# A change to a kernel

A Trainium2 kernel in raw Bass. Each change is traced through the code before it is run; then its result is given, and at the end why.

## The inputs

From the reference program:

~~~python
kernel_name = 'mk_adaln_d1_jaxref_r4_66d669'
~~~

The reference program's inputs, by name, type and shape:

~~~text
L0_attn_hidden_states: float32 [16, 512, 256]
L0_attn_Wq: float32 [256, 256]
L0_attn_bq: float32 [256]
L0_attn_Wk: float32 [256, 256]
L0_attn_bk: float32 [256]
L0_attn_Wv: float32 [256, 256]
L0_attn_bv: float32 [256]
L0_attn_dist_emb: float32 [511, 16]
L0_attn_Wo: float32 [256, 256]
L0_attn_bo: float32 [256]
L0_attn_ln_gamma: float32 [256]
L0_attn_ln_beta: float32 [256]
L0_ffn_w_router: float32 [8, 256]
L0_ffn_b_router: float32 [8]
L0_ffn_w_experts: float32 [8, 256, 256]
L0_ffn_b_experts: float32 [8, 256]
L0_c: float32 [16, 256]
L0_wmod: float32 [256, 1536]
~~~

## The kernel

This version passes the check below. Parts that the changes do not touch are left out, as marked.

~~~python
from contextlib import ExitStack
import concourse.bass as bass
from concourse import mybir
F32 = mybir.dt.float32
BF16 = mybir.dt.bfloat16
U32 = mybir.dt.uint32
ALU = mybir.AluOpType
ACT = mybir.ActivationFunctionType
P = 128
NB, S, E = 16, 512, 256
H = 16
D = E // H
M = 256
KC = E // P
TT = S // P
NE = 8
# ... lines 17 to 25 left out
GB = P // H
# ... lines 27 to 30 left out
NT = S // TB
# ... lines 32 to 34 left out
SA, CA1, GAG, GAB, SB, CB1, GB_ = range(7)
NMOD = 7
def later(engine, semaphore, value):
    if isinstance(value, int) and value <= 0:
        return
    engine.wait_ge(semaphore, value)
# ... lines 41 to 50 left out
def modulation(nc, ins, mod_d, tab_d):
    ctx = ExitStack()
    with ctx:
        def sb(name, shape, dt=F32):
            return ctx.enter_context(nc.sbuf_tensor(name, shape, dt))
        def sem(name):
            return ctx.enter_context(nc.semaphore(name))
# ... lines 58 to 87 left out
        with nc.Block() as block:
# ... lines 89 to 102 left out
            def _(act_e):
                act_e.wait_ge(loaded, 64)
                nc.scalar.activation(en[:], cT[:], ACT.Exp, scale=-1.0).then_inc(exp_done, 1)
# ... lines 106 to 114 left out
            def _(dve):
# ... lines 116 to 127 left out
                nc.vector.tensor_tensor(act[:], cT[:], rec[:], ALU.mult).then_inc(silu_done, 1)
# ... lines 129 to 135 left out
                nc.vector.tensor_tensor(parts[:, 2, :], res[:], parts[:, 1, :], ALU.subtract).then_inc(table_done, 1)
# ... lines 137 to 152 left out
                nc.vector.tensor_tensor(mod[:, GAB, :], gate[:, 0, :], beta[:], ALU.mult).then_inc(mod_done, 1)
# ... lines 154 to 160 left out
def projections(nc, ins, mod_d, h_d, qs_d, ks_d, qf_d, v_d, nb=NB):
    ctx = ExitStack()
    with ctx:
        def sb(name, shape, dt=F32):
            return ctx.enter_context(nc.sbuf_tensor(name, shape, dt))
        def ps(name, shape):
            return ctx.enter_context(nc.psum_tensor(name, shape, F32))
        def sem(name):
            return ctx.enter_context(nc.semaphore(name))
# ... lines 170 to 173 left out
        ident = sb("a_ident", [P, P])
        x = sb("a_x", [P, 2, TT, E])
        md = sb("a_mod", [P, 2, 2, E])
# ... lines 177 to 189 left out
        pT = ps("a_pT", [P, KC, S])
        pQ = ps("a_pQ", [P, 2, KC, S])
        pV = ps("a_pV", [P, TT, E])
        w_loaded = sem("a_w_loaded")
        ident_zero = sem("a_ident_zero")
        ident_done = sem("a_ident_done")
        x_loaded = [sem(f"a_x_loaded{u}") for u in range(2)]
        root_in = sem("a_root_in")
# ... lines 198 to 217 left out
        with nc.Block() as block:
            @block.sync
            def _(sp):
                for i, name in enumerate(("wq", "wk")):
                    sp.dma_start(wqk[:, i], ins[name].rearrange("(k p) n -> p k n", p=P)).then_inc(w_loaded, 16)
                    sp.dma_start(bqk[:, i], ins["b" + name[1]]).then_inc(w_loaded, 16)
                sp.dma_start(wv[:], ins["wv"].rearrange("(k p) n -> p k n", p=P)).then_inc(w_loaded, 16)
                sp.dma_start(bv[:], ins["bv"].partition_broadcast(P)).then_inc(w_loaded, 16)
                def store(pair, u):
                    b = 2 * pair + u
                    g, b8 = b // GB, b % GB
                    sp.wait_ge(h_done, b + 1)
                    sp.dma_start(h_v[b], h[:, u]).then_inc(h_stored[u], 16)
                    sp.wait_ge(vs_done, b + 1)
                    sp.dma_start(v_d[b], vs[:, u].rearrange("p h t d -> p (h t d)")).then_inc(v_stored[u], 16)
                    for i, dsts in enumerate((((qs_d, CW), (qf_d, S)), ((ks_d, CW),))):
                        sp.wait_ge(part0_done, 2 * b + i + 1)
                        sp.wait_ge(part1_done, 2 * b + i + 1)
                        sp.wait_ge(part2_done, 2 * b + i + 1)
                        for (dst, w), s, c in ((dw, s, c) for dw in dsts for s in range(3) for c in range(KC)):
                                to = dst[g, :, b8, s * D + c * (D // KC):s * D + (c + 1) * (D // KC), :, :]
                                sp.dma_start(to.rearrange("n d h w -> (d h) n w"),
                                             part[:, u, i, s, c, :].rearrange("p (n w) -> p n w", w=w)
                                             ).then_inc(q_stored[u], 16)
# ... lines 242 to 244 left out
                for u in range(2):
                    sp.wait_ge(h_stored[u], 16 * (nb // 2))
                    sp.wait_ge(v_stored[u], 16 * (nb // 2))
                    sp.wait_ge(q_stored[u], 16 * 18 * (nb // 2))
            @block.gpsimd
            def _(pool):
                def load(pair, u):
                    b = 2 * pair + u
                    later(pool, h_done, b - 1)
                    pool.dma_start(x[:, u], x_v[b]).then_inc(x_loaded[u], 16)
                    pool.dma_start(md[:, u], mod_d[b, SA:CA1 + 1, :].partition_broadcast(P)).then_inc(x_loaded[u], 16)
                load(0, 0)
                load(0, 1)
                nc.gpsimd.memset(ident[:], 0.0).then_inc(ident_zero, 1)
                pool.wait_ge(ident_zero, 1)
                nc.gpsimd.affine_select(out=ident[:], in_=ident[:], compare_op=ALU.not_equal, fill=1.0,
                                        base=0, pattern=[[-1, P]], channel_multiplier=1).then_inc(ident_done, 1)
                def modulate(pair, u):
# ... lines 263 to 266 left out
                    nc.gpsimd.tensor_tensor(h[:, u], xn[:, u], md[:, u, 1:2, :].to_broadcast([P, TT, E]),
                                            ALU.mult).then_inc(h_step, 1)
                    pool.wait_ge(h_step, b + 1)
                    nc.gpsimd.tensor_tensor(h[:, u], h[:, u], md[:, u, 0:1, :].to_broadcast([P, TT, E]),
                                            ALU.add).then_inc(h_done, 1)
# ... lines 272 to 281 left out
            def _(pe):
                pe.wait_ge(ident_done, 1)
                pe.wait_ge(w_loaded, 96)
# ... lines 285 to 311 left out
                def project(pair, u, more=True):
                    make_qk(pair, u)
                    if more:
                        turn(*((pair, 1) if u == 0 else (pair + 1, 0)))
                    make_v(pair, u)
# ... lines 317 to 325 left out
            def _(act):
                act.wait_ge(w_loaded, 96)
                def take_root(pair, u):
                    b = 2 * pair + u
                    act.wait_ge(root_in, b + 1)
                    nc.scalar.activation(root[:, u], var[:, u], ACT.Sqrt).then_inc(root_out, 1)
                def empty(pair, u):
                    b = 2 * pair + u
                    act.wait_ge(tr_done, b + 1)
                    later(act, v_done, b - 1)
                    nc.scalar.activation(hT[:, u], pT[:], ACT.Copy).then_inc(hT_done, 1)
                def split(pair, u, more=True, more_roots=True):
                    b = 2 * pair + u
                    for i in range(2):
# ... lines 340 to 342 left out
                        for c in range(KC):
                            last = nc.scalar.activation(q32[:, i, c, :], pQ[:, i, c, :], ACT.Identity,
                                                        bias=bqk[:, i, c:c + 1])
# ... lines 346 to 348 left out
                        nc.scalar.activation(part[:, u, i, 0], q32[:, i], ACT.Copy).then_inc(part0_done, 1)
                    if more:
                        empty(*((pair, 1) if u == 0 else (pair + 1, 0)))
                    for i in range(2):
# ... lines 353 to 355 left out
                        nc.scalar.activation(part[:, u, i, 1], rest[:, i], ACT.Copy).then_inc(part1_done, 1)
# ... lines 357 to 367 left out
            def _(dve):
                dve.wait_ge(w_loaded, 96)
                NSTEP = 7
                def normalise(pair, u):
# ... lines 372 to 387 left out
                    nc.vector.tensor_scalar_add(var[:, u], mv[:, u, :, 1], EPS_LN).then_inc(root_in, 1)
# ... lines 389 to 423 left out
def distances(nc, tab_d, qs_d, ks_d, r_d, ng=NG):
    ctx = ExitStack()
    with ctx:
        def sb(name, shape, dt=F32):
            return ctx.enter_context(nc.sbuf_tensor(name, shape, dt))
        def sem(name):
            return ctx.enter_context(nc.semaphore(name))
# ... lines 431 to 454 left out
        NCOL = ng * NT
# ... lines 456 to 461 left out
        with nc.Block() as block:
            @block.gpsimd
            def _(pool):
                def load_win(col, base, lc):
                    later(pool, q_units, NU * (NT * (col - 1) + lc + 1))
                    pool.dma_start(win[lc][:], tab_d[:, bass.ds(base + lc * TB, WIN)]).then_inc(win_loaded[lc], 16)
# ... lines 468 to 481 left out
                def base(col):
# ... lines 483 to 490 left out
                for tile in range(NTILE):
                    col, lc = tile // NT, tile % NT
                    more = col + 1 < NCOL
# ... lines 494 to 507 left out
            def _(pe):
# ... lines 509 to 530 left out
                def column(col, last=False):
                    for lc in range(NT):
                        more = not (last and lc == NT - 1)
# ... lines 534 to 542 left out
            def _(act):
# ... lines 544 to 549 left out
                def fill(col, lc):
                    tile = NT * col + lc
                    for n in range(NU):
# ... lines 553 to 556 left out
                        nc.scalar.activation(r[lc % 2][:, :, n * KR:(n + 1) * KR], pk[n % 2][:].rearrange("p r l -> p l r"),
                                             ACT.Copy).then_inc(k_out, 1)
# ... lines 559 to 570 left out
            def _(dve):
                def column(col, last=False):
                    for lc in range(NT):
                        tile = NT * col + lc
                        dve.wait_ge(k_out, NU * (tile + 1))
                        for n in range(NU):
                            dve.wait_ge(q_units, NU * tile + n + 1)
                            part = r[lc % 2][:, n * QL:(n + 1) * QL, :]
                            nc.vector.tensor_tensor(part, pq[n % 2][:], part, ALU.add).then_inc(q_added, 1)
                columns(dve, column)
            @block.sync
            def _(sp):
                def store(g, tile, u):
                    UP = NU // NP
                    for p in range(NP):
                        sp.wait_ge(q_added, NU * (g * NT * NT + tile) + UP * (p + 1))
                        part = TB // NP
                        to = r_d[g][tile // NT, :, bass.ds(tile % NT * TB * TB + p * part * TB, part * TB)]
                        sp.dma_start(to, r[u][:, p * part:(p + 1) * part, :].rearrange("n l r -> n (l r)")
                                     ).then_inc(r_stored[u][p], 16)
# ... lines 591 to 597 left out
def attention(nc, qf_d, ks_d, v_d, r_d, cT_d, nb=NB):
    ctx = ExitStack()
    with ctx:
        def sb(name, shape, dt=F32):
            return ctx.enter_context(nc.sbuf_tensor(name, shape, dt))
        def ps(name, shape):
            return ctx.enter_context(nc.psum_tensor(name, shape, F32))
        def sem(name):
            return ctx.enter_context(nc.semaphore(name))
        GH = 4
        CT = P // GH
        U = 2 * GH
        RR = 4
        RING = 2
# ... lines 612 to 615 left out
        ident = sb("t_ident", [P, P])
# ... lines 617 to 634 left out
        ident_done = sem("t_ident_done")
# ... lines 636 to 665 left out
        with nc.Block() as block:
            @block.gpsimd
            def _(pool):
                nc.gpsimd.memset(vx[:], 1.0).then_inc(ident_zero, 1)
                nc.gpsimd.memset(ident[:], 0.0).then_inc(ident_zero, 1)
                pool.wait_ge(ident_zero, 2)
                nc.gpsimd.affine_select(out=ident[:], in_=ident[:], compare_op=ALU.not_equal, fill=1.0,
                                        base=0, pattern=[[-1, P]], channel_multiplier=1).then_inc(ident_done, 1)
                def subtract(n, j, t):
                    pool.wait_ge(added, TT * n + t + 1)
                    nc.gpsimd.tensor_scalar(neg[:, j % RING, t, :], neg[:, j % RING, t, :],
                                            low[:, j % RING, t:t + 1], None, ALU.subtract).then_inc(pool_sub, 1)
                def copy_v(step, k):
                    G = 2 * step + k
# ... lines 680 to 682 left out
                def widen(G):
                    pool.wait_ge(inverted, G + 1)
                    later(pool, spread, G)
                    nc.gpsimd.tensor_copy(wide[:], inv[:].rearrange("p t j -> p (t j)").unsqueeze(2)
                                          .to_broadcast([P, GT, CT])).then_inc(widened, 1)
# ... lines 688 to 700 left out
            def _(sp):
# ... lines 702 to 706 left out
                def load_v(b, k):
                    G = BG * b + k
# ... lines 709 to 712 left out
                def store(b, k):
                    sp.wait_ge(scaled, BG * b + k + 1)
                    for j in range(GH):
                        row = (GH * k + j) * D
                        sp.dma_start(cT_d[b, row:row + D, :], out[j * CT:j * CT + D, k % 2, :]
                                     ).then_inc(ctx_stored[k % 2], 16)
# ... lines 719 to 728 left out
                for g in range(NG):
                    first, last = g * GB // 2, (g + 1) * GB // 2 - 1
# ... lines 731 to 742 left out
            def _(pe):
                pe.wait_ge(ident_done, 1)
# ... lines 745 to 771 left out
                def sums(G, par):
                    pe.wait_ge(emptied, G + 1)
                    later(pe, scaled, G)
                    for t in range(TT):
                        last = nc.tensor.transpose(p_i[:, t * P:(t + 1) * P], cs[:, par, t * P:(t + 1) * P], ident[:])
                    last.then_inc(summed, 1)
# ... lines 778 to 783 left out
                def head(step, j):
                    n = U * step + j
                    fixed = isinstance(n, int)
                    for t in range(TT):
                        k = TT * j + t
                        nxt = n + (t + 1) // TT
# ... lines 790 to 793 left out
                        G = 2 * step + k // GT - 1
                        if k % GT in (6, 10, 14) and (not fixed or 0 <= G < NGR):
                            weigh(G, (k // GT - 1) % 2, (k % GT - 6) // 4)
                        G = 2 * step + k // GT - 2
# ... lines 798 to 818 left out
            def _(dve):
                def add(n, j, t, step):
# ... lines 821 to 830 left out
                def invert(G):
                    dve.wait_ge(summed, G + 1)
                    sums = p_i[:].rearrange("p (t j w) -> p t j w", j=GH, w=CT)[:, :, :, D]
                    nc.vector.reciprocal(inv[:], sums).then_inc(inverted, 1)
                def scale(G, par, stores):
                    dve.wait_ge(spread, G + 1)
                    later(dve, ctx_stored[par], STORE * stores)
                    nc.vector.tensor_tensor(out[:, par, :], cs[:, par, :], p_i[:], ALU.mult).then_inc(scaled, 1)
                def head(step, j):
                    n = U * step + j
                    fixed = isinstance(n, int)
                    for t in range(TT):
# ... lines 843 to 845 left out
                        G = 2 * step + k // GT - 2
# ... lines 847 to 852 left out
            def _(act):
                def subtract(n, j, t):
                    act.wait_ge(added, TT * n + t + 1)
                    nc.scalar.activation(neg[:, j % RING, t, :], neg[:, j % RING, t, :], ACT.Identity,
                                         bias=low[:, j % RING, t:t + 1], scale=-1.0).then_inc(act_sub, 1)
                def exp(n, j, half, G):
# ... lines 859 to 862 left out
                    nc.scalar.activation(to, p_t[half][:], ACT.Exp, scale=(1.0 if half else -1.0)).then_inc(exped, 1)
                def empty(G, par):
                    act.wait_ge(weighed, TT * (G + 1))
                    later(act, scaled, G - 1)
                    nc.scalar.activation(cs[:, par, :], p_c[:], ACT.Copy).then_inc(emptied, 1)
                def head(step, j):
                    n = U * step + j
                    fixed = isinstance(n, int)
                    if not fixed or n < NH:
                        subtract(n, j, 2)
                    if not fixed or 1 <= n <= NH:
                        exp(n - 1, (j - 1) % U, 1, 2 * step + (j - 1) // GH)
                    if not fixed or n < NH:
                        subtract(n, j, 3)
                        exp(n, j, 0, 2 * step + j // GH)
                    if j % GH == GH - 1 and (not fixed or 7 <= n):
                        empty(2 * step + j // GH - 1, (j // GH - 1) % 2)
                pieces = [(qa, qf_d, run) for run in A_RUNS] + [(kb, ks_d, run) for run in B_RUNS]
                def load(b, piece):
                    u = b % 2
                    g, b8 = b // GB, b % GB
                    tensor, src, (row, stored, rows) = pieces[piece]
                    act.dma_start(tensor[row:row + rows, :, bass.ds(u * H, H), :].rearrange("r n h w -> r n (h w)"),
                                  src[g, :, b8, stored:stored + rows, :, :].rearrange("n r h w -> r n (h w)")
                                  ).then_inc(batch_loaded, 16)
                def batch(b, last=False):
                    for s in range(H // U):
                        for j in range(U):
                            head(H // U * b + s, j)
                            piece, rest = divmod(U * s + j, 2)
                            if piece < len(pieces) and not rest and not last:
                                if piece == 0:
                                    later(act, scored, TT * H * b)
                                load(b + 1, piece)
                for piece in range(len(pieces)):
                    load(0, piece)
                batch(0)
                for b in range(1, nb - 1):
                    batch(b)
                batch(nb - 1, last=True)
                for j in range(GH):
                    head(NH // U, j)
def experts(nc, ins, mod_d, h_d, cT_d, out, nb=NB):
    ctx = ExitStack()
    with ctx:
        def sb(name, shape, dt=F32):
            return ctx.enter_context(nc.sbuf_tensor(name, shape, dt))
        def ps(name, shape):
            return ctx.enter_context(nc.psum_tensor(name, shape, F32))
# ... lines 912 to 924 stand in the diff
        md = sb("e_mod", [P, 2, 4, E])
        gb = sb("e_gb", [P, 2, E])
        cT = sb("e_cT", [P, 2, KC, S])
        hb = sb("e_hb", [P, 2, TT, E])
        xb = sb("e_xb", [P, 2, TT, E])
        a = sb("e_a", [P, TT, E])
# ... lines 931 to 937 left out
        x1 = sb("e_x1", [P, 2, TT, E])
        h2 = sb("e_h2", [P, TT, E])
        h2T = sb("e_h2T", [P, 2, KC, S])
        lg = sb("e_logits", [P, TT, NE])
        best = sb("e_best", [P, TT, NE])
        at = sb("e_at", [P, TT, NE], U32)
        atf = sb("e_atf", [P, TT, NE])
# ... lines 945 to 951 stand in the diff
        y = sb("e_y", [P, 2, TT, E])
        pT = ps("e_pT", [P, KC, S])
# ... lines 954 to 966 stand in the diff
        attn_done = sem("e_attn_done")
        sums_done = sem("e_sums_done")
        a_done = sem("e_a_done")
        step = sem("e_step")
        root_in = sem("e_root_in")
        root_out = sem("e_root_out")
        x1_done = sem("e_x1_done")
        h2_done = sem("e_h2_done")
        h2_turned = sem("e_h2_turned")
        h2T_out = sem("e_h2T_out")
        routed = sem("e_routed")
        r_step = sem("e_r_step")
        mask_done = sem("e_mask_done")
        mask_turned = sem("e_mask_turned")
        mT_out = sem("e_mT_out")
        bias_done = sem("e_bias_done")
# ... lines 983 to 991 stand in the diff
        y_stored = [sem(f"e_y_stored{u}") for u in range(2)]
# ... lines 993 to 1012 stand in the diff
                    sp.dma_start(h[:, u], h_v[b]).then_inc(in_loaded[u], 16)
# ... lines 1014 to 1209 stand in the diff
                        count[0] += 1
                        instruction.then_inc(step, 1)
                        dve.wait_ge(step, NSTEP * (2 * b + i) + count[0])
                    def root_of():
                        dve.wait_ge(root_out, 2 * b + i + 1)
                    for t in range(TT):
# ... lines 1216 to 1221 left out
                    nc.vector.tensor_scalar_add(var[:], mv[:, :, 1], eps).then_inc(root_in, 1)
                    inverse_root(nc, then, inv[:], var[:], root_of, root[:], tmp[:])
                    between()
                    for t in range(TT):
                        last = nc.vector.scalar_tensor_tensor(an[:, t, :], src[:, t, :], mv[:, t, 0:1], factor,
                                                              ALU.subtract, ALU.mult)
                    then(last)
                    free()
                    for t in range(TT):
                        last = nc.vector.scalar_tensor_tensor(dst[:, t, :], an[:, t, :], inv[:, t:t + 1], term(t),
# ... lines 1232 to 1253 stand in the diff
                        instruction.then_inc(r_step, 1)
                        dve.wait_ge(r_step, 1 + 7 * b + count[0])
                    dve.wait_ge(routed, b + 1)
                    then(nc.vector.tensor_tensor(lg[:], pR, br[:].unsqueeze(1).to_broadcast([P, TT, NE]), ALU.add))
                    nc.vector.memset(tmp[:], 0.0)
                    for t in range(TT):
                        last = nc.vector.max(best[:, t, :], lg[:, t, :])
                    then(last)
                    nc.vector.memset(tmp[:], 0.0)
                    for t in range(TT):
                        last = nc.vector.max_index(at[:, t, :], best[:, t, :], lg[:, t, :])
                    then(last)
                    then(nc.vector.tensor_copy(atf[:], at[:]))
                    num = number[:].unsqueeze(1).to_broadcast([P, TT, NE])
# ... lines 1268 to 1281 stand in the diff
                            dve.wait_ge(even_step, NV * tile + n)
# ... lines 1283 to 1313 stand in the diff
    mod_d = scratch("mod_scratch", [NB, NMOD, E])
    tab_d = scratch("table_scratch", [ROWS, TAB], BF16)
    h_d = scratch("h_scratch", [NB, S, E])
    v_d = scratch("v_scratch", [NB, P, H, TT, D])
    qs_d = scratch("q_chunks_scratch", [NG, NC, GB, SD, H, CW], BF16)
    ks_d = scratch("k_chunks_scratch", [NG, NC, GB, SD, H, CW], BF16)
    qf_d = scratch("q_rows_scratch", [NG, 1, GB, SD, H, S], BF16)
    cT_d = scratch("ctx_scratch", [NB, E, S])
    r_d = [scratch(f"r{g}_scratch", [NT, P, RPITCH]) for g in range(NG)]
    modulation(nc, ins, mod_d, tab_d)
    projections(nc, ins, mod_d, h_d, qs_d, ks_d, qf_d, v_d)
    distances(nc, tab_d, qs_d, ks_d, r_d)
    attention(nc, qf_d, ks_d, v_d, r_d, cT_d)
    experts(nc, ins, mod_d, h_d, cT_d, out)
def kernel(**inputs):
# ... lines 1329 to 1336 left out
    arrays = {
# ... lines 1338 to 1341 left out
        "wv": attn("Wv"), "bv": attn("bv"), "wo": attn("Wo"), "bo": attn("bo"),
        "wr": a["L0_ffn_w_router"].T, "br": a["L0_ffn_b_router"],
        "we": a["L0_ffn_w_experts"].transpose(2, 0, 1).reshape(E, NE * E), "be": a["L0_ffn_b_experts"],
    }
    nc = bacc.Bacc("TRN2", target_bir_lowering=False, num_devices=1)
    maps, ins = {}, {}
    for name, array in arrays.items():
        array = np.ascontiguousarray(array)
        maps["in_" + name] = array
        ins[name] = nc.dram_tensor("in_" + name, array.shape, mybir.dt.from_np(array.dtype), kind="ExternalInput").ap()
    out = nc.dram_tensor("out_x", (NB, S, E), F32, kind="ExternalOutput").ap()
    program(nc, ins, out)
    return run_bass_kernel_spmd(nc, [maps], core_ids=[0]).results[0]["out_x"]
~~~

## The check

Each version is built for the chip and then run in the instruction-level simulator with its race detector on. The run must end, and the outputs must be finite and agree with the reference within bounds. A version can fail by a data race, a semaphore race, a deadlock, NaN or inf, wrong values, a read of memory that it has not written, or a refusal by the build. The simulator fills memory that was never written with NaN and refuses most reads of bytes that still belong to an earlier tile.

## Change 1, to the kernel above

~~~diff
--- before.py
+++ after.py
@@ -912,13 +912,20 @@
         def sem(name):
             return ctx.enter_context(nc.semaphore(name))
         EP = NE // 2
+        NV = EP - 1
+        SEG = 32
+        BR = 3 * SEG
         ident = sb("e_ident", [P, P])
+        identb = sb("e_identb", [P, P], BF16)
         wo = sb("e_wo", [P, KC, E])
         bo = sb("e_bo", [P, E])
         wr = sb("e_wr", [P, KC, NE])
         br = sb("e_br", [P, NE])
         we = sb("e_we", [P, KC, NE * E])
-        be = sb("e_be", [NE, E])
+        be = sb("e_be", [BR, E])
+        be_rest = sb("e_be_rest", [BR, E])
+        be_part = sb("e_be_part", [BR, 3, E], BF16)
+        bias = sb("e_bias", [BR, E], BF16)
         number = sb("e_number", [P, NE])
         h = sb("e_h", [P, 2, TT, E])
         x = sb("e_x", [P, 2, TT, E])
@@ -945,7 +952,8 @@
         first = sb("e_first", [P, TT, NE])
         second = sb("e_second", [P, TT, NE])
         mask = sb("e_mask", [P, 2, TT, NE])
-        mT = sb("e_maskT", [NE, TT, P])
+        mask3 = sb("e_mask3", [P, 2, TT, 3, SEG], BF16)
+        mT = sb("e_maskT", [BR, TT, P], BF16)
         even = sb("e_even", [P, 2, TT, E])
         odd = sb("e_odd", [P, 2, TT, E])
         last_two = sb("e_last_two", [P, 2, TT, 2, E])
@@ -954,13 +962,19 @@
         pA = ps("e_pA", [P, TT, E])
         pX = [ps(f"e_pX{i}", [P, 2, E]) for i in range(EP)]
         pR = pT[:, 0, 0:TT * NE].rearrange("p (t e) -> p t e", t=TT)
-        pM = pT[0:NE, 1, :].rearrange("e (t p) -> e t p", t=TT)
+        pM = pT[0:BR, 1, 0:S // 2].bitcast(BF16).rearrange("e (t p) -> e t p", t=TT)
         ident_zero = sem("e_ident_zero")
+        ident_step = sem("e_ident_step")
         ident_done = sem("e_ident_done")
+        be_zero = sem("e_be_zero")
+        be_loaded = sem("e_be_loaded")
+        be_step = sem("e_be_step")
+        be_done = sem("e_be_done")
+        mask_zero = sem("e_mask_zero")
         wo_loaded = sem("e_wo_loaded")
         bo_loaded = sem("e_bo_loaded")
         w_loaded = sem("e_w_loaded")
-        NW = 16 * 5
+        NW = 16 * 4
         ctx_loaded = [sem(f"e_ctx_loaded{u}") for u in range(2)]
         in_loaded = [sem(f"e_in_loaded{u}") for u in range(2)]
         gb_loaded = [sem(f"e_gb_loaded{u}") for u in range(2)]
@@ -983,9 +997,9 @@
         bias_out = sem("e_bias_out")
         x_unit = sem("e_x_unit")
         even_step = sem("e_even_step")
+        odd_first = sem("e_odd_first")
         odd_step = sem("e_odd_step")
         last_two_done = sem("e_last_two_done")
-        NV = EP - 1
         NY = 4
         y_step = sem("e_y_step")
         y_done = sem("e_y_done")
@@ -993,20 +1007,11 @@
         x_v = ins["x"].rearrange("b (p t) e -> b p t e", t=TT)
         h_v = h_d.rearrange("b (p t) e -> b p t e", t=TT)
         out_v = out.rearrange("b (p t) e -> b p t e", t=TT)
-        def batches(engine, before, each, after):
-            before()
-            for u in range(2):
-                each(0, u)
-            for pair in range(1, nb // 2 - 1):
-                for u in range(2):
-                    each(pair, u)
-            each(nb // 2 - 1, 0)
-            after()
         with nc.Block() as block:
             @block.sync
             def _(sp):
-                def load(pair, u):
-                    b = 2 * pair + u
+                def load(b):
+                    u = b % 2
                     later(sp, attn_done, b - 1)
                     sp.dma_start(cT[:, u], cT_d[b].rearrange("(k p) l -> p k l", p=P)).then_inc(ctx_loaded[u], 16)
                     later(sp, sums_done, 2 * (b - 1))
@@ -1014,196 +1019,224 @@
                     sp.dma_start(x[:, u], x_v[b]).then_inc(in_loaded[u], 16)
                     later(sp, h2_done, b - 1)
                     sp.dma_start(md[:, u], mod_d[b, GAG:CB1 + 1, :].partition_broadcast(P)).then_inc(in_loaded[u], 16)
-                def load_gate(pair, u):
-                    b = 2 * pair + u
-                    later(sp, y_done, b - 1)
-                    sp.dma_start(gb[:, u], mod_d[b, GB_, :].partition_broadcast(P)).then_inc(gb_loaded[u], 16)
                 sp.dma_start(wo[:], ins["wo"].rearrange("(k p) n -> p k n", p=P)).then_inc(wo_loaded, 16)
                 sp.dma_start(bo[:], ins["bo"].partition_broadcast(P)).then_inc(bo_loaded, 16)
-                load(0, 0)
+                load(0)
                 sp.dma_start(wr[:], ins["wr"].rearrange("(k p) n -> p k n", p=P)).then_inc(w_loaded, 16)
                 sp.dma_start(br[:], ins["br"].partition_broadcast(P)).then_inc(w_loaded, 16)
-                sp.dma_start(be[:], ins["be"]).then_inc(w_loaded, 16)
+                sp.wait_ge(be_zero, 1)
+                for s in range(3):
+                    sp.dma_start(be[s * SEG:s * SEG + NE, :], ins["be"]).then_inc(be_loaded, 16)
                 for k in range(KC):
                     sp.dma_start(we[:, k, :], ins["we"][k * P:(k + 1) * P, :]).then_inc(w_loaded, 16)
-                load(0, 1)
-                load_gate(0, 0)
-                load_gate(0, 1)
-                for pair in range(1, nb // 2):
-                    for u in range(2):
-                        load(pair, u)
-                        load_gate(pair, u)
+                load(1)
+                for u in range(2):
+                    sp.dma_start(gb[:, u], mod_d[u, GB_, :].partition_broadcast(P)).then_inc(gb_loaded[u], 16)
+                for b in range(2, nb):
+                    load(b)
             @block.gpsimd
             def _(pool):
                 nc.gpsimd.memset(ident[:], 0.0).then_inc(ident_zero, 1)
+                nc.gpsimd.memset(be[:], 0.0).then_inc(be_zero, 1)
+                nc.gpsimd.memset(mask3[:], 0.0).then_inc(mask_zero, 1)
                 pool.wait_ge(ident_zero, 1)
                 nc.gpsimd.affine_select(out=ident[:], in_=ident[:], compare_op=ALU.not_equal, fill=1.0,
-                                        base=0, pattern=[[-1, P]], channel_multiplier=1).then_inc(ident_done, 1)
+                                        base=0, pattern=[[-1, P]], channel_multiplier=1).then_inc(ident_step, 1)
+                pool.wait_ge(ident_step, 1)
+                nc.gpsimd.tensor_copy(identb[:], ident[:]).then_inc(ident_done, 1)
                 pool.wait_ge(bo_loaded, 16)
-                def sums(pair, u):
-                    b = 2 * pair + u
-                    pool.wait_ge(in_loaded[u], 48 * (pair + 1))
+                def sums(b):
+                    u = b % 2
+                    pool.wait_ge(in_loaded[u], 48 * (b // 2 + 1))
                     later(pool, a_done, b - 1)
                     later(pool, x1_done, b - 1)
-                    nc.gpsimd.tensor_tensor(hb[:, u], h[:, u], bo[:].unsqueeze(1).to_broadcast([P, TT, E]), ALU.add
-                                            ).then_inc(sums_done, 1)
-                    nc.gpsimd.tensor_tensor(xb[:, u], x[:, u], md[:, u, 1:2, :].to_broadcast([P, TT, E]), ALU.add).then_inc(sums_done, 1)
-                def finish(pair, u):
-                    b = 2 * pair + u
-                    pool.wait_ge(even_step, TT * NV * (b + 1))
-                    pool.wait_ge(odd_step, TT * NV * (b + 1))
-                    pool.wait_ge(last_two_done, TT * (b + 1))
-                    pool.wait_ge(gb_loaded[u], 16 * (pair + 1))
-                    later(pool, y_stored[u], 16 * pair)
-                    nc.gpsimd.tensor_tensor(y[:, u], even[:, u], odd[:, u], ALU.add).then_inc(y_step, 1)
+                    for t in range(TT):
+                        last = nc.gpsimd.tensor_tensor(hb[:, u, t, :], h[:, u, t, :], bo[:], ALU.add)
+                    last.then_inc(sums_done, 1)
+                    for t in range(TT):
+                        last = nc.gpsimd.tensor_tensor(xb[:, u, t, :], x[:, u, t, :], md[:, u, 1, :], ALU.add)
+                    last.then_inc(sums_done, 1)
+                def finish(b, t):
+                    u, tile = b % 2, TT * b + t
+                    pool.wait_ge(even_step, NV * (tile + 1))
+                    pool.wait_ge(odd_step, (NV - 1) * (tile + 1))
+                    pool.wait_ge(last_two_done, tile + 1)
+                    if t == 0:
+                        pool.wait_ge(gb_loaded[u], 16 * (b // 2 + 1))
+                        later(pool, y_stored[u], 16 * (b // 2))
+                    nc.gpsimd.tensor_tensor(y[:, u, t, :], even[:, u, t, :], odd[:, u, t, :], ALU.add).then_inc(y_step, 1)
                     for i in range(2):
-                        pool.wait_ge(y_step, NY * b + i + 1)
-                        nc.gpsimd.tensor_tensor(y[:, u], y[:, u], last_two[:, u, :, i, :], ALU.add).then_inc(y_step, 1)
-                    pool.wait_ge(y_step, NY * b + 3)
-                    nc.gpsimd.tensor_tensor(y[:, u], y[:, u], gb[:, u:u + 1, :].to_broadcast([P, TT, E]), ALU.mult
-                                            ).then_inc(y_step, 1)
-                    pool.wait_ge(y_step, NY * (b + 1))
-                    nc.gpsimd.tensor_tensor(y[:, u], y[:, u], x1[:, u], ALU.add).then_inc(y_done, 1)
-                    pool.wait_ge(y_done, b + 1)
+                        pool.wait_ge(y_step, NY * tile + i + 1)
+                        nc.gpsimd.tensor_tensor(y[:, u, t, :], y[:, u, t, :], last_two[:, u, t, i, :], ALU.add
+                                                ).then_inc(y_step, 1)
+                    pool.wait_ge(y_step, NY * tile + 3)
+                    nc.gpsimd.tensor_tensor(y[:, u, t, :], y[:, u, t, :], gb[:, u, :], ALU.mult).then_inc(y_step, 1)
+                    pool.wait_ge(y_step, NY * (tile + 1))
+                    nc.gpsimd.tensor_tensor(y[:, u, t, :], y[:, u, t, :], x1[:, u, t, :], ALU.add).then_inc(y_done, 1)
+                def store(b):
+                    u = b % 2
+                    pool.wait_ge(y_done, TT * (b + 1))
                     pool.dma_start(out_v[b], y[:, u]).then_inc(y_stored[u], 16)
-                def before():
-                    sums(0, 0)
-                    sums(0, 1)
-                def each(pair, u):
-                    if not isinstance(pair, int) or 2 * pair + u + 2 < nb:
-                        sums(pair + 1, u)
-                    finish(pair, u)
-                batches(pool, before, each, lambda: finish(nb // 2 - 1, 1))
+                    if b + 2 < nb:
+                        pool.dma_start(gb[:, u], mod_d[b + 2, GB_, :].partition_broadcast(P)).then_inc(gb_loaded[u], 16)
+                sums(0)
+                sums(1)
+                for b in range(nb):
+                    for t in range(TT - 1):
+                        finish(b, t)
+                    if b + 2 < nb:
+                        sums(b + 2)
+                    finish(b, TT - 1)
+                    store(b)
                 for u in range(2):
                     pool.wait_ge(y_stored[u], 16 * (nb // 2))
             @block.tensor
             def _(pe):
                 pe.wait_ge(ident_done, 1)
                 pe.wait_ge(wo_loaded, 16)
-                def project(pair, u):
-                    b = 2 * pair + u
-                    pe.wait_ge(ctx_loaded[u], 16 * (pair + 1))
-                    later(pe, bias_out, b)
+                def project(b):
+                    u = b % 2
+                    pe.wait_ge(ctx_loaded[u], 16 * (b // 2 + 1))
+                    later(pe, bias_out, b - 1)
                     for t in range(TT):
                         for k in range(KC):
                             last = nc.tensor.matmul(pA[:, t, :], cT[:, u, k, t * P:(t + 1) * P], wo[:, k, :],
                                                     start=(k == 0), stop=(k == KC - 1))
                     last.then_inc(attn_done, 1)
-                def turn_h2(pair, u):
-                    pe.wait_ge(h2_done, 2 * pair + u + 1)
-                    later(pe, mT_out, 2 * pair + u)
+                def turn_h2(b):
+                    pe.wait_ge(h2_done, b + 1)
+                    later(pe, mT_out, b)
                     for t in range(TT):
                         for c in range(KC):
                             last = nc.tensor.transpose(pT[:, c, t * P:(t + 1) * P], h2[:, t, c * P:(c + 1) * P], ident[:])
                     last.then_inc(h2_turned, 1)
-                def route(pair, u):
-                    pe.wait_ge(h2T_out, 2 * pair + u + 1)
+                def route(b):
+                    u = b % 2
+                    pe.wait_ge(h2T_out, b + 1)
                     for t in range(TT):
                         for k in range(KC):
                             last = nc.tensor.matmul(pR[:, t, :], h2T[:, u, k, t * P:(t + 1) * P], wr[:, k, :],
                                                     start=(k == 0), stop=(k == KC - 1))
                     last.then_inc(routed, 1)
-                def turn_mask(pair, u):
-                    pe.wait_ge(mask_done, 2 * pair + u + 1)
-                    for t in range(TT):
-                        last = nc.tensor.transpose(pM[:, t, :], mask[:, u, t, :], ident[:])
+                def turn_mask(b):
+                    pe.wait_ge(mask_done, b + 1)
+                    for t in range(TT):
+                        last = nc.tensor.transpose(pM[:, t, :], mask3[:, b % 2, t].rearrange("p s e -> p (s e)"), identb[:])
                     last.then_inc(mask_turned, 1)
-                def biases(pair, u):
-                    b = 2 * pair + u
+                def biases(b):
                     pe.wait_ge(mT_out, b + 1)
-                    pe.wait_ge(a_done, b + 1)
-                    for t in range(TT):
-                        last = nc.tensor.matmul(pA[:, t, :], mT[:, t, :], be[:], start=True, stop=True)
+                    pe.wait_ge(a_done, min(b + 2, nb))
+                    for t in range(TT):
+                        last = nc.tensor.matmul(pA[:, t, :], mT[:, t, :], bias[:], start=True, stop=True)
                     last.then_inc(bias_done, 1)
-                def expert(pair, u, t, first, last_n):
-                    b = 2 * pair + u
+                def expert(b, t, first, last_n):
+                    u = b % 2
                     for n in range(first, last_n):
-                        before = TT * b + t - 1
+                        before = TT * b + t
                         if n < NV:
-                            later(pe, even_step, NV * before + n + 1)
-                            later(pe, odd_step, NV * before + n + 1)
+                            later(pe, even_step, NV * (before - 1) + n + 1)
+                        if n == 0:
+                            later(pe, odd_first, before)
+                        elif n < NV:
+                            later(pe, odd_step, (NV - 1) * (before - 1) + n)
                         else:
-                            later(pe, last_two_done, before + 1)
+                            later(pe, last_two_done, before)
                         for k in range(KC):
                             last = nc.tensor.matmul(pX[n][:], h2T[:, u, k, t * P:(t + 1) * P],
                                                     we[:, k, n * 2 * E:(n + 1) * 2 * E], start=(k == 0), stop=(k == KC - 1))
                         last.then_inc(x_unit, 1)
-                def before():
-                    project(0, 0)
-                    pe.wait_ge(w_loaded, NW)
-                    turn_h2(0, 0)
-                    route(0, 0)
-                def body(pair, u, more=True):
-                    nxt = (pair, 1) if u == 0 else (pair + 1, 0)
-                    turn_mask(pair, u)
-                    expert(pair, u, 0, 0, 1)
-                    biases(pair, u)
-                    expert(pair, u, 0, 1, 2)
+                project(0)
+                pe.wait_ge(w_loaded, NW)
+                turn_h2(0)
+                route(0)
+                for b in range(nb):
+                    more = b + 1 < nb
                     if more:
-                        project(*nxt)
-                    expert(pair, u, 0, 2, EP)
-                    expert(pair, u, 1, 0, EP)
-                    expert(pair, u, 2, 0, EP)
+                        project(b + 1)
+                    turn_mask(b)
+                    expert(b, 0, 0, 1)
+                    if b == 0:
+                        pe.wait_ge(be_done, 3)
+                    biases(b)
+                    expert(b, 0, 1, EP)
+                    expert(b, 1, 0, EP)
+                    expert(b, 2, 0, EP)
                     if more:
-                        turn_h2(*nxt)
-                    expert(pair, u, 3, 0, 1)
+                        turn_h2(b + 1)
+                    expert(b, 3, 0, 1)
                     if more:
-                        route(*nxt)
-                    expert(pair, u, 3, 1, EP)
-                def each(pair, u):
-                    body(pair, u)
-                def after():
-                    body(nb // 2 - 1, 1, more=False)
-                batches(pe, before, each, after)
+                        route(b + 1)
+                    expert(b, 3, 1, EP)
             @block.scalar
             def _(act):
-                def take_root(pair, u, i):
-                    act.wait_ge(root_in, 2 * (2 * pair + u) + i + 1)
+                def take_root(b, i):
+                    act.wait_ge(root_in, 2 * b + i + 1)
                     nc.scalar.activation(root[:], var[:], ACT.Sqrt).then_inc(root_out, 1)
-                def empty(pair, u):
-                    b = 2 * pair + u
+                def empty(b):
                     act.wait_ge(h2_turned, b + 1)
                     later(act, x_unit, TT * EP * (b - 1))
-                    nc.scalar.activation(h2T[:, u], pT[:], ACT.Copy).then_inc(h2T_out, 1)
-                def take_last_two(pair, u, t):
-                    b = 2 * pair + u
+                    nc.scalar.activation(h2T[:, b % 2], pT[:], ACT.Copy).then_inc(h2T_out, 1)
+                def take_mask(b):
+                    act.wait_ge(mask_turned, b + 1)
+                    later(act, bias_done, b)
+                    nc.scalar.activation(mT[:], pM, ACT.Copy).then_inc(mT_out, 1)
+                def take_bias(b):
+                    act.wait_ge(bias_done, b + 1)
+                    nc.scalar.activation(even[:, b % 2], pA[:], ACT.Copy).then_inc(bias_out, 1)
+                def take_first_odd(b, t):
+                    u = b % 2
                     if t == 0:
-                        later(act, y_done, b - 1)
+                        later(act, y_done, TT * (b - 1))
+                    act.wait_ge(x_unit, EP * (TT * b + t) + 1)
+                    nc.scalar.activation(odd[:, u, t, :], pX[0][:, 1, :], ACT.Copy,
+                                         scale=mask[:, u, t, 1:2]).then_inc(odd_first, 1)
+                def take_last_two(b, t):
+                    u = b % 2
                     act.wait_ge(x_unit, EP * (TT * b + t + 1))
                     for i in range(2):
                         last = nc.scalar.activation(last_two[:, u, t, i, :], pX[EP - 1][:, i, :], ACT.Copy,
                                                     scale=mask[:, u, t, NE - 2 + i:NE - 1 + i])
                     last.then_inc(last_two_done, 1)
-                def body(pair, u, more=True):
-                    b = 2 * pair + u
-                    nxt = (pair, 1) if u == 0 else (pair + 1, 0)
-                    act.wait_ge(mask_turned, b + 1)
-                    later(act, bias_done, b)
-                    nc.scalar.activation(mT[:], pM, ACT.Copy).then_inc(mT_out, 1)
-                    act.wait_ge(bias_done, b + 1)
-                    later(act, y_step, NY * (b - 2) + 1)
-                    nc.scalar.activation(even[:, u], pA[:], ACT.Copy).then_inc(bias_out, 1)
+                take_root(0, 0)
+                take_root(0, 1)
+                empty(0)
+                for b in range(nb):
+                    more = b + 1 < nb
+                    take_mask(b)
+                    take_first_odd(b, 0)
                     if more:
-                        take_root(*nxt, 0)
-                    take_last_two(pair, u, 0)
-                    take_last_two(pair, u, 1)
+                        take_root(b + 1, 0)
+                    take_bias(b)
+                    take_last_two(b, 0)
+                    take_first_odd(b, 1)
                     if more:
-                        take_root(*nxt, 1)
-                    take_last_two(pair, u, 2)
+                        take_root(b + 1, 1)
+                    take_last_two(b, 1)
+                    take_first_odd(b, 2)
+                    take_last_two(b, 2)
                     if more:
-                        empty(*nxt)
-                    take_last_two(pair, u, 3)
-                def before():
-                    take_root(0, 0, 0)
-                    take_root(0, 0, 1)
-                    empty(0, 0)
-                batches(act, before, body, lambda: body(nb // 2 - 1, 1, more=False))
+                        empty(b + 1)
+                    take_first_odd(b, 3)
+                    take_last_two(b, 3)
             @block.vector
             def _(dve):
                 NSTEP = 8
                 for e in range(NE):
                     last = nc.vector.memset(number[:, e:e + 1], float(e))
                 last.then_inc(r_step, 1)
+                def split_biases():
+                    dve.wait_ge(be_loaded, 48)
+                    nc.vector.tensor_copy(be_part[:, 0], be[:]).then_inc(be_step, 1)
+                    dve.wait_ge(be_step, 1)
+                    nc.vector.tensor_tensor(be_rest[:], be[:], be_part[:, 0], ALU.subtract).then_inc(be_step, 1)
+                    dve.wait_ge(be_step, 2)
+                    nc.vector.tensor_copy(be_part[:, 1], be_rest[:]).then_inc(be_step, 1)
+                    dve.wait_ge(be_step, 3)
+                    nc.vector.tensor_tensor(be_part[:, 2], be_rest[:], be_part[:, 1], ALU.subtract).then_inc(be_step, 1)
+                    dve.wait_ge(be_step, 4)
+                    for s in range(3):
+                        rows = slice(s * SEG, (s + 1) * SEG)
+                        nc.vector.tensor_copy(bias[rows, :], be_part[rows, s]).then_inc(be_done, 1)
                 def normalise(src, factor, term, dst, eps, b, i, free, between=lambda: None):
                     count = [0]
                     def then(instruction):
@@ -1232,22 +1265,22 @@
                                                               ALU.mult, ALU.add)
                     assert count[0] == NSTEP
                     return last
-                def attn_norm(pair, u, between=lambda: None):
-                    b = 2 * pair + u
+                def attn_norm(b, between=lambda: None):
+                    u = b % 2
                     dve.wait_ge(attn_done, b + 1)
                     dve.wait_ge(sums_done, 2 * (b + 1))
                     later(dve, h2_done, b)
                     nc.vector.tensor_tensor(a[:], pA[:], hb[:, u], ALU.add).then_inc(a_done, 1)
                     dve.wait_ge(a_done, b + 1)
                     normalise(a, md[:, u, 0, :], lambda t: xb[:, u, t, :], x1[:, u], EPS_ATTN, b, 0,
-                              lambda: later(dve, y_done, b - 1), between).then_inc(x1_done, 1)
-                def x1_norm(pair, u):
-                    b = 2 * pair + u
+                              lambda: later(dve, y_done, TT * (b - 1)), between).then_inc(x1_done, 1)
+                def x1_norm(b, between=lambda: None):
+                    u = b % 2
                     dve.wait_ge(x1_done, b + 1)
                     normalise(x1[:, u], md[:, u, 3, :], lambda t: md[:, u, 2, :], h2, EPS_LN, b, 1,
-                              lambda: later(dve, h2_turned, b)).then_inc(h2_done, 1)
-                def route(pair, u):
-                    b = 2 * pair + u
+                              lambda: later(dve, h2_turned, b), between).then_inc(h2_done, 1)
+                def route(b):
+                    u = b % 2
                     count = [0]
                     def then(instruction):
                         count[0] += 1
@@ -1268,14 +1301,13 @@
                     then(nc.vector.tensor_tensor(first[:], num, atf[:, :, 0:1].to_broadcast([P, TT, NE]), ALU.is_equal))
                     then(nc.vector.tensor_tensor(second[:], num, atf[:, :, 1:2].to_broadcast([P, TT, NE]), ALU.is_equal))
                     then(nc.vector.tensor_tensor(mask[:, u], first[:], second[:], ALU.add))
-                    dve.sem_inc(mask_done, 1)
-                def combine(pair, u, t, first=0, last_n=NV):
-                    b = 2 * pair + u
+                    nc.vector.tensor_copy(mask3[:, u, :, :, 0:NE], mask[:, u].unsqueeze(2).to_broadcast([P, TT, 3, NE])
+                                          ).then_inc(mask_done, 1)
+                def combine(b, t, first=0, last_n=NV):
+                    u, tile = b % 2, TT * b + t
                     if t == 0 and first == 0:
                         dve.wait_ge(bias_out, b + 1)
-                        later(dve, y_step, NY * (b - 2) + 1)
                     for n in range(first, last_n):
-                        tile = TT * b + t
                         dve.wait_ge(x_unit, EP * tile + n + 1)
                         m = mask[:, u, t, :]
                         if n:
@@ -1283,31 +1315,31 @@
                         nc.vector.scalar_tensor_tensor(even[:, u, t, :], pX[n][:, 0, :], m[:, 2 * n:2 * n + 1],
                                                        even[:, u, t, :], ALU.mult, ALU.add).then_inc(even_step, 1)
                         if n:
-                            dve.wait_ge(odd_step, NV * tile + n)
+                            if n == 1:
+                                dve.wait_ge(odd_first, tile + 1)
+                            else:
+                                dve.wait_ge(odd_step, (NV - 1) * tile + n - 1)
                             nc.vector.scalar_tensor_tensor(odd[:, u, t, :], pX[n][:, 1, :], m[:, 2 * n + 1:2 * n + 2],
                                                            odd[:, u, t, :], ALU.mult, ALU.add).then_inc(odd_step, 1)
-                        else:
-                            nc.vector.tensor_scalar(odd[:, u, t, :], pX[n][:, 1, :], m[:, 1:2], None, ALU.mult
-                                                    ).then_inc(odd_step, 1)
-                def before():
-                    attn_norm(0, 0)
-                    x1_norm(0, 0)
-                    dve.wait_ge(w_loaded, NW)
-                    route(0, 0)
-                def each(pair, u):
-                    nxt = (pair, 1) if u == 0 else (pair + 1, 0)
-                    combine(pair, u, 0, 0, 2)
-                    attn_norm(*nxt, lambda: combine(pair, u, 0, 2, NV))
-                    combine(pair, u, 1)
-                    x1_norm(*nxt)
-                    combine(pair, u, 2)
-                    combine(pair, u, 3, 0, 1)
-                    route(*nxt)
-                    combine(pair, u, 3, 1, NV)
-                def after():
-                    for t in range(TT):
-                        combine(nb // 2 - 1, 1, t)
-                batches(dve, before, each, after)
+                attn_norm(0)
+                x1_norm(0)
+                dve.wait_ge(w_loaded, NW)
+                dve.wait_ge(mask_zero, 1)
+                route(0)
+                split_biases()
+                for b in range(nb):
+                    more = b + 1 < nb
+                    if more:
+                        attn_norm(b + 1, lambda: combine(b, 0))
+                        x1_norm(b + 1, lambda: combine(b, 1))
+                    else:
+                        combine(b, 0)
+                        combine(b, 1)
+                    combine(b, 2)
+                    combine(b, 3, 0, 1)
+                    if more:
+                        route(b + 1)
+                    combine(b, 3, 1, NV)
 def program(nc, ins, out):
     def scratch(name, shape, dt=F32):
         return nc.dram_tensor(name, shape, dt, kind="Internal").ap()
~~~

### Trace

1. The diff by hunk:
   - Declarations: `NV`, `SEG`=32, `BR`=96. New `identb`, `be_rest`, `be_part`, `bias`, `mask3`. `be` grows to 96 rows. `mT` and `pM` become bf16 on 96 partitions. New semaphores, and `NW` drops to 64.
   - SP: `load(b)`; `be` loaded three times; only the first two `gb` loads stay here.
   - Pool: extra memsets and `identb`; sums and finish per tile; `store` reloads `gb`.
   - PE: `project(b + 1)` moves before `turn_mask(b)` and `biases(b)`; bf16 mask turn and bias matmul; waits on `odd_first`.
   - ACT: `take_first_odd` is new, and the order changes.
   - DVE: `split_biases`, the copy to `mask3`, `odd` only for n=1,2, and two `between` calls.

2. Load counts. `w_loaded` gets `wr`, `br` and two `we` pieces, 4*16=64=`NW`. `be_loaded` gets three DMAs, and `be_loaded, 48` means all of them landed. They follow `be_zero`, so rows 8..31 of each segment are zero. These counts agree.

3. Bias arithmetic. `be_part[:, 0]` = bf16(be), the rest is split again, and part 2 is the remainder. `be_step` waits 1,2,3,4 separate each write from its reader. `bias[rows, :]` takes part s on partitions 32s..32s+31, the same partitions in source and destination. `mask3[p,t,s,e]` turns to row 32s+e, so the 96-row product is mask times the sum of the three parts. Columns e≥8 are zero by the Pool memset, and `mask_zero` precedes `route(0)`. `be_done, 3` is waited by PE before the first use. The values hold to about fp32.

4. Legality. `pM` is 256 fp32 columns seen as 512 bf16, or 4 tiles of 128, inside one bank. The Trainium skill's PSUM page says a transpose writes its input dtype uncast, and that 2-byte pairs land properly with unit step and even aligned runs; a run here is 128 elements at 256-byte offsets. Input [128,96] with the bf16 identity gives [96,128]. ACT may read bf16 from PSUM. The `mask3` copy has three free dimensions on each side. Pool touches only SBUF. SBUF growth is about 4 KiB on a kernel whose printed tensors sum to roughly 150 KiB, so no sum is needed.

5. Does `pA` survive the new order? `project(b+1)` waits `bias_out` ≥ b, so ACT has read `biases(b-1)`. `biases(b)` waits `a_done` ≥ min(b+2,16), so DVE has read `project(b+1)`. Trips: b=0 waits 2, b=7 waits 9, b=15 waits 16. Each wait matches its producer.

6. Is there a cycle? Batch b: PE runs `project(b+1)`, `turn_mask(b)`, `expert(b,0,0,1)`. ACT runs `take_mask` and `take_first_odd(b,0)`, then `take_root(b+1,0)`, which needs DVE statistics after `a_done`; DVE needs `attn_done` b+2 and `sums_done` 2(b+2). Pool issued `sums(b+1)` before `finish(b-1,3)`, or at the start for b=0, and of the finishes of batch b-1 it needs only `finish(b-1,0..2)`. The root returns before `take_bias`, and PE's `biases(b)` needs only `mT_out` and `a_done`. DVE then enters `combine(b,0)` with `bias_out` coming. `take_first_odd(b,1)` needs `expert(b,1,0)`, which needs `combine(b,0)`, earlier on DVE than `x1_norm(b+1)`. That norm's root follows on ACT, then `combine(b,1)`, `h2_done`, `turn_h2(b+1)`, `empty(b+1)`, `route(b+1)`. Every edge points backwards. At b=15 the roots, empty and norms are all skipped by `more`.

7. Expert counts at tile T. n=0 waits `even_step` 3(T-1)+1 and `odd_first` T. n=1 waits 3(T-1)+2 and `odd_step` 2(T-1)+1. n=2 waits 3(T-1)+3 and 2(T-1)+2. n=3 waits `last_two_done` T. T=0 gives nothing positive; T=1 gives 1/1, 2/1, 3/2, 1; T=63 gives 187/63 for n=0. DVE makes exactly two `odd_step` per tile, and n=1 waits `odd_first` T+1 before reading ACT's bytes. Finish waits 3(T+1) and 2(T+1), which match.

8. The removed waits on `y_step` guarded `even[:, u]` against Pool's read of batch b-2. Does anything replace them? `take_first_odd(b,0)` waits `y_done` ≥ 4(b-1), which covers all tiles of batch b-2, and `take_bias(b)` and `take_last_two(b,0)` follow it on ACT. DVE writes `even` and `odd` only after `bias_out` and `odd_first`. For b=2 the wait is 4. The removal is covered, `odd` and `last_two` included.

9. `gb`. Pool reloads `gb[:, u]` after `y_done` ≥ 4(b+1), past the last multiply. `gb_loaded[u]` had already been waited at 16*(b//2+1), so the increments do not overlap. `y` is rewritten only after `y_stored[u]` ≥ 16*(b//2). `x1[:, u]` waits `y_done` 4(b-1). `y_step` runs 4T+1..4T+4 within each tile.

10. Mask buffers. `mask[:, u]` is read by ACT up to `take_last_two(b-1,3)`. DVE rewrites it in `route(b+1)`, after `x_unit` of tile (b,3), which PE issues after waiting `last_two_done` for batch b-1. `mask3` follows `mask_turned`, `mT_out` and `bias_out` in the same way. `mT` waits `bias_done` b. The seven `then` calls in `route` keep `1 + 7 * b` right. `mask` is complete before its copy, and the copy carries `mask_done`.

11. Pool `sums`: only the last of four instructions increments. The GPSIMD page of the Trainium skill says each core works its own partitions in turn and completion needs all eight cores, so the last completion covers the earlier tiles; no tile reads another's output.

12. `pX[0]` is [P,2,256] fp32, one 2 KiB bank. ACT now reads half 1 and DVE reads half 0. At t=0 `bias_out` puts ACT first, but at t=1,2,3 both wait only for `x_unit` 4T+1, so the two reads may coincide. The PSUM page of the Trainium skill warns that two engines on one bank × quadrant collide, reads against reads included. This is a real hazard on silicon. No bytes are written by either, and PE's next write waits for both readers. Whether the check counts a read against a read is not shown by the code. This suspicion stays open.

13. Weighing. Counts, buffer reuse, operands and values all close. The riskiest new access is the ACT read of `pX[0][:, 1, :]`: against PE's overwrite it is closed by `later(pe, odd_first, before)`, but against DVE's read it is unordered for three tiles of four. As neither read changes data, a pass is the likelier forecast, with a bank conflict as the main alternative.

Verdict before the run: it passes the check (chance of passing: 71 in 100).

### Result

The version failed with a data race.

~~~text
PsumBankConflict: PSUM bank conflict (core 0): DVE READ(e_pX0) and the earlier Activation READ(e_pX0) both use PSUM bank 4, partitions 0-31, and nothing orders them: the earlier instruction is Activation instruction #2079 and engine DVE is only synchronized with Activation instructions through #2076.
Prior Instruction I-37723 : ACT Activation wait:S[e_x_unit]>=9 out=[dt.float32@e_odd_set+512:[[2048, 128], [1, 256]]] in=[dt.float32@e_pX0_set+256:[[512, 128], [1, 256]], 0, dt.float32@e_mask_set+17:[[64, 128], [1, 1]], 0] func=ActivationFunctionType.Copy  update:S[e_odd_first]++1
Current Instruction I-38435 : DVE TensorScalarPtr wait:S[e_x_unit]>=9 out=[dt.float32@e_even_set+512:[[2048, 128], [1, 256]]] in=[dt.float32@e_pX0_set:[[512, 128], [1, 256]], dt.float32@e_mask_set+16:[[64, 128], [1, 1]], dt.float32@e_even_set+512:[[2048, 128], [1, 256]]] op0=AluOpType.mult reverse0=False op1=AluOpType.add reverse1=False apply_transpose=False is_tensor_scalar_addr=False is_scalar_tensor_tensor=True is_tensor_tensor_scan=False negate_second_output=False  update:S[e_even_step]++1
~~~

## Trying a fix

Step 12 found this fault. The message shows it at `e_x_unit` >= 9, tile 2: Activation #2079 and DVE both read `e_pX0`, bank 4, while DVE knows Activation only through #2076. DVE must wait for `odd_first` at n=0, where one wait orders the remaining tiles too.

~~~diff
--- before.py
+++ after.py
@@ -1310,4 +1310,6 @@
                     for n in range(first, last_n):
                         dve.wait_ge(x_unit, EP * tile + n + 1)
+                        if n == 0:
+                            dve.wait_ge(odd_first, tile + 1)
                         m = mask[:, u, t, :]
                         if n:
~~~

DVE's n=0 read now follows ACT's read of the same bank, and PE's next write still waits for both. The new risk is a deadlock. At tile 3, `take_first_odd` follows `empty(b + 1)`, which needs `h2_done`, already given by DVE, and `turn_h2(b + 1)`; neither needs this combine. The counts run one per tile. A second fault hidden later in the run remains possible, but none shows in the other bank accesses. Chance of passing: 88 in 100.

The patched version stopped with an error in the simulator.

~~~text
RuntimeError: Attempt to update semaphore #209 e_gb_loaded0 in software dma but it must start at 0 and instead its value is 16
~~~

### A second try, on top of the first

The bank conflict is gone, and the run now shows an error that it hid. Semaphore #209, `e_gb_loaded0`, holds 16 when a software DMA first updates it, where 0 is required. Change 1 splits its producers: SP issues the `gb` loads of batches 0 and 1, a hardware-generated DMA each, and Pool's `store(b)` issues those from batch 2 on. `store(0)` follows `finish(0, 0)`, which waits for `gb_loaded[0]` at 16, so that value is certain; `gb_loaded[1]` has the same slip. The counts are right, but the kind of DMA changes midway. All loads on one semaphore must come from one kind. Moving the first two to Pool keeps the reload in `store`. No other printed semaphore of `experts` mixes SP and Pool DMAs: `y_stored` is Pool's alone.

~~~diff
--- before.py
+++ after.py
@@ -1031,6 +1031,4 @@
                     sp.dma_start(we[:, k, :], ins["we"][k * P:(k + 1) * P, :]).then_inc(w_loaded, 16)
                 load(1)
-                for u in range(2):
-                    sp.dma_start(gb[:, u], mod_d[u, GB_, :].partition_broadcast(P)).then_inc(gb_loaded[u], 16)
                 for b in range(2, nb):
                     load(b)
@@ -1080,4 +1078,6 @@
                     if b + 2 < nb:
                         pool.dma_start(gb[:, u], mod_d[b + 2, GB_, :].partition_broadcast(P)).then_inc(gb_loaded[u], 16)
+                for u in range(2):
+                    pool.dma_start(gb[:, u], mod_d[u, GB_, :].partition_broadcast(P)).then_inc(gb_loaded[u], 16)
                 sums(0)
                 sums(1)
~~~

Each `gb_loaded[u]` now starts at 0 with a Pool DMA and rises by 16 per load, so the waits at 16 * (b // 2 + 1) keep their meaning. The first loads wait for nothing that could block, and `projections` already issues the same broadcast form from Pool. The remaining risk lies in what the stopped run did not reach: the later batches and the comparison of values, where the traced counts close. Chance of passing: 88 in 100.

The patched version passed the check.

The run confirms the two patches together; the patched version was not run on a chip. They cure the bank conflict and the mixed semaphore. Given up is the overlap of the two `pX[0]` reads, and SP no longer issues the first two `gb` loads; the `n == 1` wait is now redundant. "must come from one kind" says more than the message, which requires only a start at 0 for the software DMA.

## Why change 1 failed

The deciding rule is in the Trainium skill's PSUM page: two engines may not use one bank and quadrant at the same time, even for two reads. A chip would be harmed when the reads overlap, since the page measured ScalarE-read with VectorE-read raising `PSUM_COLLISION` and mostly returning wrong data. Before the change DVE alone read `pX[0]`, and ACT alone read the last bank.

The second rule comes from the simulator: a semaphore must stand at 0 when a software DMA first updates it. Before the change SP issued every `gb` load, so no software DMA updated `gb_loaded`. What a chip does with the mixed order was not shown.

The trace in hindsight. Step 12 found the exact pair and cited the rule with "reads against reads included". Step 13 then chose a pass because "neither read changes data". No bytes in PSUM change, but that such a pair is therefore harmless was assumed: the same page says colliding readers mostly get wrong data, and the check fails a version for a data race. The finding should have decided the forecast.

Step 12 also miscounts, and step 13 repeats it with "unordered for three tiles of four". t=1 is ordered in every batch but the last: `combine(b, 1)` runs as `between` in `x1_norm(b + 1)`, after `root_of`, and ACT issues `take_first_odd(b, 1)` before `take_root(b + 1, 1)`. Only t=2 and t=3 are open there; at b=15 no root is taken, so t=1 opens too. This is why tile 2 failed first and not tile 1.

Step 9 checked the counts and the reuse of `gb` but not which engine issues each load. Its statement that the increments do not overlap holds, yet it does not answer the rule that stopped the first try.

To carry over. When a change moves one half of a PSUM bank's evacuation to another engine, look for a wait that orders the two engines' reads in every tile, and treat an unordered read pair on one bank and quadrant as a failure. Note which tiles are ordered only by an unrelated wait, such as a root. When a change moves some of a semaphore's DMAs from SP to Pool, check that the first software DMA finds it at 0, as well as the counts.
